# Final residual add moved into the last output phase, and layer normalisation split into four pieces pipelined across GpSimd, ScalarE, VectorE and the store queue

A Trainium2 kernel in raw Bass, reviewed for correctness before it was run.

## The reference

~~~python
import numpy as np
import jax
import jax.numpy as jnp
def _softmax(x, axis=-1):
    return jax.nn.softmax(x, axis=axis)
def _gelu(x):
    return jax.nn.gelu(x, approximate=True)
def _silu(x):
    return jax.nn.silu(x)
def _sigmoid(x):
    return jax.nn.sigmoid(x)
def _layernorm(x, axis=-1, eps=1e-05):
    m = jnp.mean(x, axis=axis, keepdims=True)
    v = jnp.var(x, axis=axis, keepdims=True)
    return (x - m) / jnp.sqrt(v + eps)
def _scatter_add(tgt, idx, src, axis=0):
    return tgt.at[idx].add(src)
def _segment_sum(src, seg, n):
    return jax.ops.segment_sum(src, seg, n)
kernel_name = 'mk_gnn_resnorm_d1_gnn_r8_9a40d8'
def setup_inputs(seed: int=0):
    np.random.seed(seed)
    _w = jnp.asarray
    def _rec_inputs():
        import jax
        import jax.numpy as jnp
        _gk = jax.random.key(seed)
        x = -0.0004942 + 1 * jax.random.normal(jax.random.fold_in(_gk, 1), (6250, 128), jnp.float32)
        src = jax.random.randint(jax.random.fold_in(_gk, 2), (100000,), 0, 6250, jnp.int32)
        dst = jax.random.randint(jax.random.fold_in(_gk, 3), (100000,), 0, 6250, jnp.int32)
        _o = jnp.argsort(dst, stable=True)
        src = src[_o]
        dst = dst[_o]
        edge_type_6 = jax.random.randint(jax.random.fold_in(_gk, 12), (100000,), 0, 6, jnp.int32)
        node_type_3 = jax.random.randint(jax.random.fold_in(_gk, 13), (6250,), 0, 3, jnp.int32)
        return (x, src, dst, edge_type_6, node_type_3)
    x, src, dst, edge_type_6, node_type_3 = _rec_inputs()
    def _L0_gnn_setup():
        import jax, jax.numpy as jnp
        import numpy as np
        N, E, D_IN, H, HD = (3750, 30000, 128, 4, 32)
        NT, ET, L = (3, 6, 5)
        D = H * HD
        def typed_linear(x, types, W):
            out = jnp.zeros((x.shape[0], W.shape[-1]), x.dtype)
            for t in range(W.shape[0]):
                out = out + jnp.where((types == t)[:, None], x @ W[t], jnp.float32(0.0))
            return out
        def typed_linear_heads(xe, types, W):
            out = jnp.zeros(xe.shape, xe.dtype)
            for t in range(W.shape[1]):
                yt = jnp.einsum('ehd,hdo->eho', xe, W[:, t])
                out = out + jnp.where((types == t)[:, None, None], yt, jnp.float32(0.0))
            return out
        def hgt_conv(x, src, dst, ntype, etype, Wk, Wq, Wv, Wa, pri, att, msg, skip):
            n = x.shape[0]
            k = typed_linear(x, ntype, Wk).reshape(n, H, HD)
            q = typed_linear(x, ntype, Wq).reshape(n, H, HD)
            v = typed_linear(x, ntype, Wv).reshape(n, H, HD)
            kw = typed_linear_heads(k[src], etype, att)
            a = jnp.sum(kw * q[dst], axis=-1) * pri[:, etype].T / np.float32(np.sqrt(HD))
            amax = jax.ops.segment_max(a, dst, num_segments=n)
            amax = jnp.where(jnp.isfinite(amax), amax, jnp.float32(0.0))
            ae = jnp.exp(a - amax[dst])
            w = ae / jax.ops.segment_sum(ae, dst, num_segments=n)[dst]
            m = typed_linear_heads(v[src], etype, msg) * w[:, :, None]
            h = jax.ops.segment_sum(m, dst, num_segments=n).reshape(n, D)
            h = typed_linear(h, ntype, Wa)
            alpha = jax.nn.sigmoid(skip)[ntype][:, None]
            return h * alpha + x * (jnp.float32(1.0) - alpha)
        key = jax.random.key(seed)
        ks = jax.random.split(key, 12)
        s_in = np.float32(1.0 / np.sqrt(D_IN))
        s_d = np.float32(1.0 / np.sqrt(D))
        s_hd = np.float32(1.0 / np.sqrt(HD))
        return dict(x=jax.random.normal(ks[0], (N, D_IN), jnp.float32), Wk=jax.random.normal(ks[1], (L, NT, D_IN, D), jnp.float32) * s_in, Wq=jax.random.normal(ks[2], (L, NT, D_IN, D), jnp.float32) * s_in, Wv=jax.random.normal(ks[3], (L, NT, D_IN, D), jnp.float32) * s_in, Wa=jax.random.normal(ks[4], (L, NT, D, D), jnp.float32) * s_d, rel_pri=jnp.ones((L, H, ET), jnp.float32), rel_att=jax.random.normal(ks[5], (L, H, ET, HD, HD), jnp.float32) * s_hd, rel_msg=jax.random.normal(ks[6], (L, H, ET, HD, HD), jnp.float32) * s_hd, skip=jnp.ones((L, NT), jnp.float32), src=jax.random.randint(ks[7], (E,), 0, N, jnp.int32), dst=jax.random.randint(ks[8], (E,), 0, N, jnp.int32), ntype=jax.random.randint(ks[9], (N,), 0, NT, jnp.int32), etype=jax.random.randint(ks[10], (E,), 0, ET, jnp.int32))
    _L0_gnn_all = _L0_gnn_setup()
    _L0_gnn_in = {k: v for k, v in _L0_gnn_all.items() if k in ('Wk', 'Wq', 'Wv', 'Wa', 'rel_pri', 'rel_att', 'rel_msg', 'skip')}
    del _L0_gnn_all
    return {'x': x, 'src': src, 'dst': dst, 'edge_type_6': edge_type_6, 'node_type_3': node_type_3, 'L0_gnn_Wk': _L0_gnn_in['Wk'], 'L0_gnn_Wq': _L0_gnn_in['Wq'], 'L0_gnn_Wv': _L0_gnn_in['Wv'], 'L0_gnn_Wa': _L0_gnn_in['Wa'], 'L0_gnn_rel_pri': _L0_gnn_in['rel_pri'], 'L0_gnn_rel_att': _L0_gnn_in['rel_att'], 'L0_gnn_rel_msg': _L0_gnn_in['rel_msg'], 'L0_gnn_skip': _L0_gnn_in['skip']}
def reference(x, src, dst, edge_type_6, node_type_3, L0_gnn_Wk, L0_gnn_Wq, L0_gnn_Wv, L0_gnn_Wa, L0_gnn_rel_pri, L0_gnn_rel_att, L0_gnn_rel_msg, L0_gnn_skip):
    import jax
    import jax.numpy as jnp
    def _L0_gnn_ref(x, Wk, Wq, Wv, Wa, rel_pri, rel_att, rel_msg, skip, src, dst, ntype, etype):
        import jax, jax.numpy as jnp
        import numpy as np
        N, E, D_IN, H, HD = (3750, 30000, 128, 4, 32)
        NT, ET, L = (3, 6, 5)
        D = H * HD
        def typed_linear(x, types, W):
            out = jnp.zeros((x.shape[0], W.shape[-1]), x.dtype)
            for t in range(W.shape[0]):
                out = out + jnp.where((types == t)[:, None], x @ W[t], jnp.float32(0.0))
            return out
        def typed_linear_heads(xe, types, W):
            out = jnp.zeros(xe.shape, xe.dtype)
            for t in range(W.shape[1]):
                yt = jnp.einsum('ehd,hdo->eho', xe, W[:, t])
                out = out + jnp.where((types == t)[:, None, None], yt, jnp.float32(0.0))
            return out
        def hgt_conv(x, src, dst, ntype, etype, Wk, Wq, Wv, Wa, pri, att, msg, skip):
            n = x.shape[0]
            k = typed_linear(x, ntype, Wk).reshape(n, H, HD)
            q = typed_linear(x, ntype, Wq).reshape(n, H, HD)
            v = typed_linear(x, ntype, Wv).reshape(n, H, HD)
            kw = typed_linear_heads(k[src], etype, att)
            a = jnp.sum(kw * q[dst], axis=-1) * pri[:, etype].T / np.float32(np.sqrt(HD))
            amax = jax.ops.segment_max(a, dst, num_segments=n)
            amax = jnp.where(jnp.isfinite(amax), amax, jnp.float32(0.0))
            ae = jnp.exp(a - amax[dst])
            w = ae / jax.ops.segment_sum(ae, dst, num_segments=n)[dst]
            m = typed_linear_heads(v[src], etype, msg) * w[:, :, None]
            h = jax.ops.segment_sum(m, dst, num_segments=n).reshape(n, D)
            h = typed_linear(h, ntype, Wa)
            alpha = jax.nn.sigmoid(skip)[ntype][:, None]
            return h * alpha + x * (jnp.float32(1.0) - alpha)
        h = x
        for l in range(L):
            h = hgt_conv(h, src, dst, ntype, etype, Wk[l], Wq[l], Wv[l], Wa[l], rel_pri[l], rel_att[l], rel_msg[l], skip[l])
        return h
    x = _layernorm(x + _L0_gnn_ref(x, L0_gnn_Wk, L0_gnn_Wq, L0_gnn_Wv, L0_gnn_Wa, L0_gnn_rel_pri, L0_gnn_rel_att, L0_gnn_rel_msg, L0_gnn_skip, src, dst, node_type_3, edge_type_6), axis=-1)
    return x
_drawn_inputs = setup_inputs
def setup_inputs(seed=0):
    import zlib
    import numpy as np
    out = dict(_drawn_inputs(seed))
    spreads = {'L0_gnn_rel_pri': (1.0, 0.6), 'L0_gnn_skip': (1.0, 0.6)}
    factors = {'L0_gnn_Wk': 8.0,
     'L0_gnn_Wq': 8.0,
     'L0_gnn_Wv': 8.0,
     'L0_gnn_Wa': 8.0,
     'L0_gnn_rel_att': 8.0,
     'L0_gnn_rel_msg': 8.0}
    for name, (base, spread) in spreads.items():
        noise = np.random.default_rng([zlib.crc32(name.encode()), seed]).standard_normal(out[name].shape)
        drawn = base * np.exp(spread * noise) if base else spread * noise
        out[name] = jnp.asarray(drawn.astype(out[name].dtype))
    for name, factor in factors.items():
        out[name] = (out[name] * factor).astype(out[name].dtype)
    return out
~~~

## The kernel before

This version passed the check below.

Parts that the change does not touch are left out, as marked.

~~~python
from contextlib import ExitStack
import concourse.bass as bass
from concourse import mybir
F32 = mybir.dt.float32
BF16 = mybir.dt.bfloat16
I32 = mybir.dt.int32
ALU = mybir.AluOpType
ACT = mybir.ActivationFunctionType
AX = mybir.AxisListType.X
P = 128
N, E, D, H, HD = 6250, 100000, 128, 4, 32
NT, ET, L = 3, 6, 5
TILES = -(-N // P)
LAST = N - (TILES - 1) * P
CHUNKS = -(-E // P)
CB = -(-CHUNKS // P)
STEPS = CHUNKS + TILES - 1
QUADS = -(-STEPS // 4)
SP_ = 4 * QUADS
BS, BQ = 32, 8
BLOCKS = QUADS // BQ
assert BLOCKS * BQ == QUADS and BS * H == P and BS == 4 * BQ
RING = 2 * BQ
LAG = BQ + 4
ITERS = (QUADS - 2 * RING) // RING
assert QUADS == 2 * RING + ITERS * RING
TU = 8
TITERS = (TILES - 1 - 2 * TU) // TU
assert TILES == 2 * TU + TITERS * TU + 1
ROW = 2 * D
AW = D + H
BIG = 1.5e38
NO_DST = 30000.0
EPS = 1e-5
R4 = D // 32
def gnn(nc, x, src, dst, etype, ntype, Wk, Wq, Wv, Wa, pri, att, msg, skip, out):
    table = nc.dram_tensor("table", (TILES * P * ET, ROW), F32, kind="Internal").ap()
    table_tiles = table.rearrange("(t p e) c -> t p (e c)", p=P, e=ET)
    with ExitStack() as ctx:
        def sb(name, shape, dt=F32):
            return ctx.enter_context(nc.sbuf_tensor(name, shape, dt))
        def sem(name):
            return ctx.enter_context(nc.semaphore(name))
        ps = ctx.enter_context(nc.psum_tensor("ps", [P, 8, 512], F32))
# ... lines 45 to 100 left out
        fade = sb("fade", [P, H])
        flat = rows[:].rearrange("p a b c -> p (a b c)")
        off = [0]
        def carve(*shape):
            n = 1
            for v in shape:
                n *= v
            v = flat[:, off[0]:off[0] + n]
            off[0] += n
            assert off[0] <= RING * 4 * ROW
# ... lines 111 to 119 left out
        s_load = sem("graph_loaded")
        s_x = sem("x_loaded")
        s_pool0 = sem("constants_ready")
        s_pre = sem("prepare_dve")
# ... lines 124 to 141 left out
        s_hn = sem("denominators_ready")
        s_g = sem("wa_product")
        s_h = sem("h_updated")
        s_gath = [sem(f"gathered{i}") for i in range(RING)]
        s_idx = sem("indices_ready")
        s_oh = [sem(f"onehot_ready{i}") for i in range(2)]
        s_ohp = sem("onehot_transposed")
        s_ohT = sem("onehot_copied")
        s_qe = sem("q_expanded")
        s_dot = sem("dots_done")
        s_wm = sem("weighted_ready")
        s_ohf = sem("onehot32_ready")
        s_agg = sem("summed")
        s_add = sem("accumulated")
        s_smp = sem("softmax_products")
        s_smd = sem("softmax_dve")
        s_sme = sem("exp_done")
        s_act = sem("gates_and_roots")
        s_out = sem("out_stored")
        def positions(eng, body):
            for k in range(RING):
                body(k, k, 0, k // BQ)
            with eng.Fori(0, ITERS) as it:
                for k in range(RING):
                    body(it * RING + (RING + k), k, it + 1, it * 2 + (2 + k // BQ))
            for q in range(QUADS - RING, QUADS + LAG + 1):
                body(q, q % RING, q // RING, q // BQ)
        def tiles(eng, body):
            for k in range(TU):
                body(k, k % 2, k // 2)
            with eng.Fori(0, TITERS) as it:
                for k in range(TU):
                    body(it * TU + (TU + k), k % 2, it * (TU // 2) + (TU + k) // 2)
            for k in range(TILES - TU - 1, TILES):
                body(k, k % 2, k // 2)
        def stores_before(l, b, pair):
            return (l * (TILES - TILES // 2 if b == 0 else TILES // 2) + pair) * 16
        def at(i, n=1):
            return bass.ds(i, n)
# ... lines 181 to 185 left out
        def is_first(v, n=1):
            return isinstance(v, int) and v < n
        def beyond(v, total=QUADS):
            return isinstance(v, int) and v >= total
        def summed(q):
            a = q - LAG
            return None if is_first(a, 0) or beyond(a) else a
        def piece(slot, n):
            k = slot % BQ
            return (None, None) if k > 3 or is_first(n) or beyond(n - 1, BLOCKS) else (k, n - 1)
        def is_last(v, total):
            return isinstance(v, int) and v == total - 1
        def hold(eng, semaphore, value):
            eng.wait_ge(semaphore, value)
            eng.sem_inc(s_held, 1)
        def end_phase(eng, number):
            eng.drain().then_inc(s_phase, 1)
            hold(eng, s_phase, 5 * number)
        PER = 3
        def number(l, k):
            return 2 + l * PER + k
        def layers(eng, edges_, output_, project_, last=None):
            end_phase(eng, 1)
            project_(0, 0)
            end_phase(eng, 2)
            def one(l):
                edges_(l)
                end_phase(eng, number(l, 1))
                output_(l)
                end_phase(eng, number(l, 2))
            with eng.Fori(0, L - 1) as l:
                one(l)
                project_(l + 1, 1)
                end_phase(eng, number(l, 3))
            one(L - 1)
            if last:
                last()
        def tr_base(l, out_):
            return l * (2 * TILES) + (TILES if out_ else 0)
        SM = 4
        raw_dst = flat[:, 8192:8192 + CB * P]
        dst_f = flat[:, 8192 + CB * P:8192 + 2 * CB * P]
        step_dst = flat[:, 8192 + 2 * CB * P:8192 + 2 * CB * P + SP_]
        raw_src = flat[:, 11264:11264 + CB * P]
        idx_f = flat[:, 11264 + CB * P:11264 + 2 * CB * P]
        iota_s = flat[:, 13312:13312 + SP_]
        step_chunk = flat[:, 13312 + SP_:13312 + 2 * SP_]
        def prep_arrays():
            return ((dst_f.rearrange("p (k c) -> p k c", k=CB), 0),
                    (idx_f.rearrange("p (k c) -> p k c", k=CB), 1))
        def prep_sel(kb):
            return flat[:, 1024 + kb * SP_:1024 + (kb + 1) * SP_]
        def prep_dst():
            return step_dst
        block = ctx.enter_context(nc.Block())
        @block.sync
        def _(sp):
            full = (E // P) // P
            rest = E // P - full * P
            tail = E - (E // P) * P
            for a, b in ((dst, 0), (src, 1), (etype, 2)):
                v = (raw_dst, raw_src, flat[:, 0:CB * P])[b]
                v = v.bitcast(I32).rearrange("p (k c) -> p k c", k=CB)
                sp.wait_ge(s_pool0, 3)
                sp.dma_start(v[:, 0:full, :], a[0:full * P * P].rearrange("(k p c) -> p k c", p=P, c=P)
                             ).then_inc(s_load, 16)
                sp.dma_start(v[0:rest, full, :],
                             a[full * P * P:(full * P + rest) * P].rearrange("(p c) -> p c", c=P)
                             ).then_inc(s_load, 16)
                sp.dma_start(v[rest:rest + 1, full, 0:tail],
                             a[E - tail:E].rearrange("(p c) -> p c", p=1)).then_inc(s_load, 16)
            nt_raw = oh[:].rearrange("p a b c -> p (a b c)").bitcast(I32)[:, 0:TILES]
            sp.dma_start(nt_raw[:, 0:TILES - 1],
                         ntype[0:(TILES - 1) * P].rearrange("(t p) -> p t", p=P),
                         allow_slow_non_contiguous=True).then_inc(s_load, 16)
            sp.dma_start(nt_raw[0:LAST, TILES - 1:TILES],
                         ntype[(TILES - 1) * P:N].rearrange("(p t) -> p t", t=1)).then_inc(s_load, 16)
            sp.dma_start(alpha[:, :, 0:NT], skip.rearrange("(o l) t -> o l t", o=1).broadcast_to((P, L, NT))
                         ).then_inc(s_load, 16)
            sp.dma_start(h[:, 0:TILES - 1, :], x[0:(TILES - 1) * P, :].rearrange("(t p) c -> p t c", p=P)
                         ).then_inc(s_x, 16)
            sp.dma_start(h[0:LAST, TILES - 1, :], x[(TILES - 1) * P:N, :]).then_inc(s_x, 16)
            sp.wait_ge(s_x, 32)
            def weights(l):
                for w, d in ((wk, Wk), (wq, Wq), (wv, Wv)):
# ... lines 271 to 273 left out
                for hh in range(H):
                    a, b = HD * hh, HD * hh + HD
                    for w, d in ((attw, att), (msgw, msg)):
                        sp.dma_start(w[a:b, :, :],
                                     d[at(l), hh, :, :, :].rearrange("l t i o -> (l i) t o")).then_inc(s_w, 16)
                sp.dma_start(priw[:], pri[at(l), :, :].broadcast_to((P, H, ET))).then_inc(s_w, 16)
            WN = 16 * (3 * R4 + 2 * H + 1)
            def wa_load(l):
                for r in range(R4):
                    sp.dma_start(wa[32 * r:32 * r + 32, :, :],
                                 Wa[at(l), :, r:D:R4, :].rearrange("l t i o -> (l i) t o")).then_inc(s_wa, 16)
            def types_load():
                whole = (TILES - 1) * P
                sp.dma_start(type_row[:, 0:whole].bitcast(I32),
                             ntype[0:whole].rearrange("(o n) -> o n", o=1).broadcast_to((P, whole))
                             ).then_inc(s_types, 16)
                sp.dma_start(type_row[:, whole:N].bitcast(I32),
                             ntype[whole:N].rearrange("(o n) -> o n", o=1).broadcast_to((P, LAST))
                             ).then_inc(s_types, 16)
            def edges_(l):
                wa_load(l)
                hold(sp, s_wa, l * (16 * R4) + 16 * R4)
                if not isinstance(l, int):
                    weights(l + 1)
                    hold(sp, s_w, l * WN + 2 * WN)
            def output_(l):
                if not isinstance(l, int):
                    types_load()
            def project_(l, later):
                if not later:
                    types_load()
                def body(t, b, pair):
                    hold(sp, s_tabk, l * TILES + t + 1)
                    hold(sp, s_tabv, l * TILES + t + 1)
                    sp.dma_start(table_tiles[at(t), :, :].rearrange("t p c -> (t p) c"),
                                 tab[:, b].rearrange("p e c -> p (e c)")).then_inc(s_tabst[b], 16)
                tiles(sp, body)
                for b in range(2):
                    n = TILES - TILES // 2 if b == 0 else TILES // 2
                    hold(sp, s_tabst[b], l * (n * 16) + n * 16)
            sp.wait_ge(s_pool0, 3)
            weights(0)
            sp.wait_ge(s_w, WN)
            def last():
                xin = flat[:, 0:TILES * D].rearrange("p (t c) -> p t c", t=TILES)
                sp.dma_start(xin[:, 0:TILES - 1, :],
                             x[0:(TILES - 1) * P, :].rearrange("(t p) c -> p t c", p=P)).then_inc(s_x, 16)
                sp.dma_start(xin[0:LAST, TILES - 1, :], x[(TILES - 1) * P:N, :]).then_inc(s_x, 16)
                sp.wait_ge(s_h, L * TILES + 1)
                sp.dma_start(out[0:(TILES - 1) * P, :].rearrange("(t p) c -> p t c", p=P),
                             h[:, 0:TILES - 1, :]).then_inc(s_out, 16)
                sp.dma_start(out[(TILES - 1) * P:N, :], h[0:LAST, TILES - 1, :]).then_inc(s_out, 16)
                sp.wait_ge(s_out, 32)
            layers(sp, edges_, output_, project_, last)
        @block.gpsimd
        def _(pool):
            pool.memset(raw_dst[:, (CB - 1) * P:CB * P].bitcast(I32),
                        int(NO_DST)).then_inc(s_pool0, 1)
            pool.memset(raw_src[:, (CB - 1) * P:CB * P].bitcast(I32), 0)
            pool.memset(flat[:, (CB - 1) * P:CB * P].bitcast(I32), 0)
            pool.memset(h[:, TILES - 1, :], 0.0)
            pool.memset(oh[:].rearrange("p a b c -> p (a b c)").bitcast(I32)[:, TILES - 1:TILES], 0)
            pool.drain().then_inc(s_pool0, 2)
            pool.memset(ones[:], 1.0)
            pool.memset(zeros[:], 0.0)
            pool.iota(iota_n[:], [[1, P]], base=0, channel_multiplier=0,
                      allow_small_or_imprecise_dtypes=True)
            pool.iota(iota_nb[:], [[1, P]], base=0, channel_multiplier=0,
                      allow_small_or_imprecise_dtypes=True)
            pool.iota(iota_p[:], [[0, 1]], base=0, channel_multiplier=1,
                      allow_small_or_imprecise_dtypes=True)
            pool.iota(iota_s, [[1, SP_]], base=0,
                      channel_multiplier=0, allow_small_or_imprecise_dtypes=True)
            pool.drain().then_inc(s_pool0, 1)
            def edges_(l):
                def body(q, slot, use, n):
                    if beyond(q):
                        return
                    if not is_first(q, RING):
                        hold(pool, s_wm, l * QUADS + q - (RING - 1))
                    half = slot // BQ
                    if is_first(q):
                        pool.tensor_copy(idx_now[:], idx[:, 0:2 * BS].rearrange("p (a c) -> p a c", a=2))
                        pool.drain()
                    if slot % BQ == 0 and not is_first(q, RING):
                        hold(pool, s_idx, l * (BLOCKS - 2) + n - 1)
                    for j in range(4):
                        c = 4 * (slot % BQ) + j
                        pool.indirect_dma_start(
                            out=rows[:, slot, j, :], out_offset=None, in_=table,
                            in_offset=bass.IndirectOffsetOnAxis(ap=idx_now[:, half, c:c + 1], axis=0)
                        ).then_inc(s_gath[slot], 16)
                positions(pool, body)
            def output_(l):
                hold(pool, s_hn, l + 1)
                def body(t, b, pair):
                    if not is_first(t, 2):
                        hold(pool, s_tr, tr_base(l, 1) + t - 1)
                    pool.tensor_tensor(staged[:, b, :].rearrange("p (r h c) -> p h c r", r=R4, h=H),
                                       acc[:, at(t), 0:D].rearrange("p a (h c r) -> p (a h) c r", h=H, r=R4),
                                       rden[:, at(t), :].rearrange("p a (h c r) -> p (a h) c r", c=1, r=1
                                                                   ).broadcast_to((P, H, HD // R4, R4)), ALU.mult)
                    pool.drain().then_inc(s_hm, 1)
                tiles(pool, body)
            def project_(l, later):
                def body(t, b, pair):
                    if not is_first(t, 2):
                        hold(pool, s_tr, tr_base(l, 0) + t - 1)
                    pool.tensor_copy(staged[:, b, :].rearrange("p (r i) -> p r i", r=R4),
                                     h[:, at(t), :].rearrange("p a (i r) -> p r (a i)", r=R4))
                    pool.drain().then_inc(s_hm, 1)
                tiles(pool, body)
            layers(pool, edges_, output_, project_)
        @block.tensor
        def _(pe):
            cnt = prod[:, 0, 0:TILES]
            pe.wait_ge(s_pre, 1)
            pe.matmul(ps[0:TILES - 1, 0, 0:1], cnt[:, 1:TILES], ones[:, 0:1], start=True,
                      stop=True).then_inc(s_prepe, 1)
            pe.wait_ge(s_pre, 2)
            below = wmsg[:].rearrange("p a b c -> p (a b c)")[0:TILES - 1, 0:SP_]
            for k in range(2):
                last = pe.matmul(ps[:, k, 0:SP_ // 2], ones[0:TILES - 1, :],
                                 below[:, k * (SP_ // 2):(k + 1) * (SP_ // 2)], start=True, stop=True)
            last.then_inc(s_prepe, 1)
            pe.wait_ge(s_pre, 3)
            for a, (arr, _) in enumerate(prep_arrays()):
                for k in range(2):
                    for kb in range(CB):
                        last = pe.matmul(ps[:, 2 + 2 * a + k, 0:SP_ // 2], arr[:, kb, :],
                                         prep_sel(kb)[:, k * (SP_ // 2):(k + 1) * (SP_ // 2)],
# ... lines 405 to 412 left out
            last.then_inc(s_prepe, 1)
            for a, v in enumerate((acc_, qn)):
                pe.wait_ge(s_pre, 5 + a)
                v = v[:].rearrange("p t c -> p (t c)")
                for n in range(BLOCKS):
                    pe.transpose(psf[:, n * P:(n + 1) * P], v[:, n * P:(n + 1) * P], ident[:])
                if a == 0:
                    pe.matmul(ps[:, 7, 0:BLOCKS], prod[:, 1, P:2 * P], dloc[:, 0:BLOCKS * BS:BS], start=True, stop=True)
                pe.drain().then_inc(s_prepe, 1)
            def project_(l, later):
                def go(t, b):
                    if not is_first(t, 2):
# ... lines 425 to 427 left out
                def products(t, b):
                    o = 1 - b
                    pe.wait_ge(s_kvT, l * TILES + t)
                    if not is_first(t, 2):
                        pe.wait_ge(s_tabk, l * TILES + t - 1)
                        pe.wait_ge(s_tabv, l * TILES + t - 1)
                    for a, w in enumerate((attw, msgw)):
                        for hh in range(H):
                            last = pe.matmul(ps[:, 4 + hh, a * ET * HD:(a + 1) * ET * HD],
# ... lines 437 to 440 left out
                def body(t, b, pair):
                    if is_first(t):
                        go(0, 0)
                    if not is_last(t, TILES):
                        go(t + 1, 1 - b)
                    pe.wait_ge(s_hmT, tr_base(l, 0) + t + 1)
                    if not is_first(t, 2):
                        pe.wait_ge(s_kvT, l * TILES + t - 1)
                        pe.wait_ge(s_qn, l * TILES + t - 1)
                    for a, w in enumerate((wk, wv)):
                        for t3 in range(NT):
                            pe.matmul(ps[:, 2 + b, a * P:(a + 1) * P], w[:, t3, :], hmT[:, b, t3, :],
# ... lines 453 to 461 left out
                tiles(pe, body)
            def output_(l):
                def go(t, b):
                    if not is_first(t, 2):
# ... lines 466 to 468 left out
                def body(t, b, pair):
# ... lines 470 to 474 left out
                    if not is_first(t, 2):
                        pe.wait_ge(s_h, l * TILES + t - 1)
                    pe.matmul(ps[:, 2 + b, 0:NT * D], aggT[:, b, :], wa[:].rearrange("p t c -> p (t c)"),
                              start=True, stop=True).then_inc(s_g, 1)
                tiles(pe, body)
            def edges_(l):
                def turn_onehot(q, b, pair):
                    pe.wait_ge(s_oh[b], l * (QUADS // 2) + pair + 1)
# ... lines 483 to 549 left out
        def _(act):
            def project_(l, later):
                def v_half(t, b, pair):
                    act.wait_ge(s_tabp, l * TILES + t + 1)
# ... lines 554 to 561 left out
                def body(t, b, pair):
# ... lines 563 to 568 left out
                    if not is_first(t):
                        v_half(t - 1, 1 - b, pair - 1 + b)
                    if is_last(t, TILES):
                        v_half(t, b, pair)
                tiles(act, body)
            def output_(l):
                def body(t, b, pair):
                    act.wait_ge(s_tr, tr_base(l, 1) + t + 1)
# ... lines 577 to 579 left out
                tiles(act, body)
            def edges_(l):
                squares = prod[:, 1, :].bitcast(BF16).rearrange("p (u c) -> p u c", u=2)
                def onehot(out_, q, b, turn, used=None):
                    if isinstance(q, int):
                        act.drain()
                    for j in range(4):
# ... lines 587 to 593 left out
                def body(q, slot, use, n):
# ... lines 595 to 600 left out
                        if not is_first(q, 2):
                            act.wait_ge(s_qe, l * QUADS + q - 1)
                        act.copy(ohT[:, b].rearrange("p s c -> p (s c)"),
                                 ps[:, 0, :].bitcast(BF16)[:, 0:4 * P]).then_inc(s_ohT, 1)
                    k, m = piece(slot, n)
                    if k == 3:
                        act.wait_ge(s_smd, l * (SM * BLOCKS) + SM * m + 3)
                        act.activation(fade4[:, 1, :], fade4[:, 0, :], ACT.Exp)
                        act.activation(aT[:], aT[:], ACT.Exp).then_inc(s_sme, 1)
                    if b == 0 and not beyond(q + 2):
                        onehot(oh, q + 2, b, turn).then_inc(s_oh[b], 1)
                    a = summed(q + 1)
                    if a is not None:
                        onehot(ohf, a, 1 - b, turn + 1 + b, None if is_first(a, 2) else l * QUADS + a - 1).then_inc(s_ohf, 1)
                positions(act, body)
            act.wait_ge(s_load, 16 * 12)
            act.activation(beta[:, :, 0:NT], alpha[:, :, 0:NT], ACT.Exp, scale=-1.0).then_inc(s_act, 1)
            def last():
                act.wait_ge(s_smd, L * SM * BLOCKS + 1)
                act.activation(prod[:, 0, 0:TILES], prod[:, 1, 0:TILES], ACT.Sqrt).then_inc(s_act, 1)
            layers(act, edges_, output_, project_, last)
        @block.vector
        def _(dve):
            f2 = "p a b c -> p (a b c)"
            half = SP_ // 2
            dve.wait_ge(s_pool0, 4)
            dve.tensor_scalar(ident[:], iota_n[:], iota_p[:], None, ALU.is_equal)
            dve.tensor_scalar(identb[:], iota_n[:], iota_p[:], None, ALU.is_equal)
            for e, lane in enumerate((0, P - 1)):
                dve.tensor_scalar(pick[:, e, :], iota_p[:].broadcast_to((P, 4)), float(lane), None, ALU.is_equal)
            dve.wait_ge(s_load, 16 * 12)
            (dstf, _), (idxf, _) = prep_arrays()
            dve.tensor_copy(dstf, raw_dst.bitcast(I32).rearrange("p (k c) -> p k c", k=CB))
            dve.scalar_tensor_tensor(
                out=idxf, in0=raw_src.bitcast(I32).rearrange("p (k c) -> p k c", k=CB),
                scalar=float(ET), in1=flat[:, 0:CB * P].bitcast(I32).rearrange("p (k c) -> p k c", k=CB),
                op0=ALU.mult, op1=ALU.add)
            dve.drain()
            scratch = wmsg[:].rearrange(f2)[:, 0:CB * P]
            for t in range(1, TILES):
                dve.tensor_scalar(scratch.rearrange("p (k c) -> p k c", k=CB), dstf, float(P * t), None,
                                  ALU.is_lt, ALU.add, accum_out=prod[:, 0, t:t + 1])
                if t < TILES - 1:
                    dve.drain()
            dve.drain().then_inc(s_pre, 1)
            T1 = TILES - 1
            whole = prod[0:T1, 1, 0:1].bitcast(I32)
            rank = prod[0:T1, 1, 1:2]
            dve.wait_ge(s_prepe, 1)
            dve.tensor_copy(whole, ps[0:T1, 0, 0:1])
            dve.drain()
            dve.tensor_scalar(whole, whole, 7, None, ALU.arith_shift_right)
            dve.drain()
            dve.tensor_scalar(rank, whole, float(CHUNKS - 1), None, ALU.min)
            dve.drain()
            dve.tensor_tensor(rank, rank, iota_p[0:T1, :], ALU.add)
            dve.drain()
            dve.tensor_scalar(wmsg[:].rearrange(f2)[0:T1, 0:SP_], iota_s[0:T1, :], rank, None, ALU.is_gt)
# ... lines 659 to 662 left out
            dve.tensor_copy(two(tile_of[:]), ps[0:1, 0:2, 0:half])
            dve.tensor_tensor(two(step_chunk), two(iota_s), ps[:, 0:2, 0:half], ALU.subtract)
            dve.drain()
            for kb in range(CB):
                dve.tensor_scalar(prep_sel(kb), step_chunk, float(-P * kb), iota_p[:], ALU.add, ALU.is_equal)
            dve.drain().then_inc(s_pre, 1)
            dve.wait_ge(s_prepe, 3)
# ... lines 670 to 672 left out
            dve.scalar_tensor_tensor(out=two(dloc[:]), in0=ps[:, 0:2, 0:half], scalar=float(-P),
                                     in1=two(prep_dst()), op0=ALU.mult, op1=ALU.add)
            def repeated(v):
                return v[:, 0:4 * QUADS].rearrange("p (s h) -> p s h", h=1).broadcast_to((P, 4 * QUADS, H))
            dstr, dlocr = (v[:].rearrange("p t c -> p (t c)")[:, 0:BLOCKS * P].rearrange("p (s h) -> p s h", h=H)
                           for v in (acc_, qn))
            dve.tensor_scalar(prod[:, 1, P:2 * P], ones[:], ident[:, 0:1], None, ALU.mult)
            dve.tensor_copy(dstr, repeated(prep_dst()))
            dve.drain()
            dve.tensor_copy(dlocr, repeated(dloc[:]))
            dve.drain().then_inc(s_pre, 1)
            def to_cap(o, v):
                return dve.tensor_scalar(o, v, 2 * BIG, -BIG, ALU.mult, ALU.add)
            dve.wait_ge(s_prepe, 4)
            first = flat[0:H, 0:SP_]
            last_ = flat[0:H, 1024:1024 + SP_]
            one = flat[0:H, 2048:2048 + SP_]
            same = flat[0:H, 3072:3072 + SP_]
# ... lines 691 to 705 left out
            NB = BLOCKS * P
# ... lines 707 to 734 left out
            gate = prod[:, 1, 16:16 + L * NT].rearrange("p (l t) -> p l t", l=L)
            dve.wait_ge(s_act, 1)
            dve.tensor_scalar(gate, beta[:, :, 0:NT], 1.0, None, ALU.add)
            dve.drain()
# ... lines 739 to 748 left out
            dve.tensor_scalar(beta[:], alpha[:], -1.0, 1.0, ALU.mult, ALU.add)
            def project_(l, later):
                dve.tensor_scalar(priw[:], priw[:], float(HD) ** -0.5, None, ALU.mult)
                dve.memset(type_row[:, N:TILES * P].bitcast(I32), 0)
# ... lines 753 to 785 left out
                tiles(dve, body)
            def output_(l):
                dve.tensor_scalar(rden, acc[:, :, D:AW], 0.5, None, ALU.max)
                dve.tensor_tensor(share, tmask[:], alpha[:, at(l), :].rearrange("p a (t c) -> p (a t) c", c=1
# ... lines 790 to 797 left out
                def body(t, b, pair):
                    hrow = h[:, at(t), :].rearrange("p a c -> p (a c)")
                    dve.wait_ge(s_g, l * TILES + t + 1)
                    for t3 in range(NT):
# ... lines 802 to 804 left out
                        if t3 < NT - 1:
                            dve.drain()
                    last.then_inc(s_h, 1)
                tiles(dve, body)
            def edges_(l):
                def onehot(q, b):
                    for j in range(4):
# ... lines 812 to 814 left out
                def softmax_piece(k, n, par):
# ... lines 816 to 862 left out
                    if k == 3:
                        dve.tensor_copy(weight[:, par, :], ps[:, 1, P:2 * P])
                        dve.scalar_tensor_tensor(
                            out=fade[:], in0=ps[:, 1, 2 * P:2 * P + H],
                            scalar=meets[:, 0, at(n)], in1=meets[:, 1, at(n)].broadcast_to((P, H)),
                            op0=ALU.mult, op1=ALU.add)
                    dve.drain().then_inc(s_smd, 1)
                def body(q, slot, use, n):
                    b = slot % 2
# ... lines 872 to 876 left out
                    if a is not None:
# ... lines 878 to 882 left out
                        dve.tensor_tensor(
                            wmsg[:, b, :, 0:D].rearrange("p s (h c) -> p s h c", h=H),
                            rows[:, aslot, :, D:ROW].rearrange("p s (h c) -> p s h c", h=H),
                            w.rearrange("p s (h c) -> p s h c", c=1).broadcast_to((P, 4, H, HD)), ALU.mult)
                        dve.tensor_copy(wmsg[:, b, :, D:AW], w).then_inc(s_wm, 1)
                    if slot % BQ == 2 and not is_first(n) and not beyond(n + 1, BLOCKS):
                        dve.tensor_copy(idx_now[:, 1 - slot // BQ, :], idx[:, at((n + 1) * BS, BS)]).then_inc(s_idx, 1)
                    if b == 1 and not beyond(q + 2):
                        dve.wait_ge(s_ohp, l * QUADS + q + 1)
                        onehot(q + 2, b).then_inc(s_oh[b], 1)
# ... lines 893 to 895 left out
                    def add_window(i):
                        if c is not None:
                            window = acc_[:, at(ts[2 * i], 2), :].rearrange("p a c -> p (a c)")
                            dve.tensor_tensor(window, window, ps[:, 4 + 2 * (1 - b) + i, 0:2 * AW], ALU.add)
                    if not beyond(q):
                        dve.wait_ge(s_qe, l * QUADS + q + 1)
                        dve.wait_ge(s_gath[slot], (l * (QUADS // RING) + use) * 64 + 64)
                        dve.tensor_tensor(prod[:, 0, :].rearrange("p (s c) -> p s c", s=4),
                                          ps[:, 2 + b, :].rearrange("p (s c) -> p s c", s=4),
                                          rows[:, slot, :, 0:D], ALU.mult)
                    if c is not None:
                        dve.wait_ge(s_agg, l * QUADS + c + 1)
                    add_window(0)
                    dve.drain()
                    if not beyond(q):
                        dve.tensor_reduce(score[:, slot // BQ, (slot % BQ) * 4 * H:(slot % BQ + 1) * 4 * H
                                                ].rearrange("p (s h) -> p s h", h=H),
                                          prod[:, 0, :].rearrange("p (s h c) -> p s h c", s=4, h=H),
                                          AX, ALU.add).then_inc(s_dot, 1)
                    add_window(1)
                    if c is None:
                        dve.drain()
                    else:
                        dve.drain().then_inc(s_add, 1)
                    if a is not None and aslot % BQ == 0 and not is_first(a):
                        t0 = tiles_of(a, mybir.EngineType.DVE)[0]
                        msgs = acc[:, at(t0), 0:D].rearrange("p a (h c) -> p (a h) c", h=H)
                        exps = acc[:, at(t0), D:AW].rearrange("p a h -> p (a h)")
                        dve.tensor_tensor(msgs, msgs, fade[:].rearrange("p (h c) -> p h c", c=1
                                                                       ).broadcast_to((P, H, HD)), ALU.mult)
                        dve.tensor_tensor(exps, exps, fade[:], ALU.mult)
                        dve.drain()
                    k, m = piece(slot, n)
                    if k is not None:
                        softmax_piece(k, m, 1 - slot // BQ)
                positions(dve, body)
            def last():
                xin = flat[:, 0:TILES * D].rearrange("p (t c) -> p t c", t=TILES)
                stat = prod[:, 1, 0:TILES]
                bc = stat.rearrange("p (t c) -> p t c", c=1).broadcast_to((P, TILES, D))
                dve.wait_ge(s_x, 64)
                dve.tensor_tensor(h[:, 0:TILES - 1, :], h[:, 0:TILES - 1, :], xin[:, 0:TILES - 1, :], ALU.add)
                dve.tensor_tensor(h[0:LAST, TILES - 1, :], h[0:LAST, TILES - 1, :], xin[0:LAST, TILES - 1, :], ALU.add)
                dve.drain()
                dve.tensor_reduce(stat, h[:], AX, ALU.add)
                dve.drain()
                dve.tensor_scalar(stat, stat, 1.0 / D, None, ALU.mult)
                dve.drain()
                dve.tensor_tensor(h[:], h[:], bc, ALU.subtract)
                dve.drain()
                dve.tensor_tensor(acc[:, :, 0:D], h[:], h[:], ALU.mult)
                dve.drain()
                dve.tensor_reduce(stat, acc[:, :, 0:D], AX, ALU.add)
                dve.drain()
                dve.tensor_scalar(stat, stat, 1.0 / D, EPS, ALU.mult, ALU.add)
                dve.drain().then_inc(s_smd, 1)
                dve.wait_ge(s_act, 2)
                dve.reciprocal(stat, prod[:, 0, 0:TILES])
                dve.drain()
                dve.tensor_tensor(h[:], h[:], bc, ALU.mult)
                dve.drain().then_inc(s_h, 1)
            layers(dve, edges_, output_, project_, last)
_INS = ['x', 'src', 'dst', 'edge_type_6', 'node_type_3', 'L0_gnn_Wk', 'L0_gnn_Wq', 'L0_gnn_Wv', 'L0_gnn_Wa',
        'L0_gnn_rel_pri', 'L0_gnn_rel_att', 'L0_gnn_rel_msg', 'L0_gnn_skip']
def kernel(**inputs):
    import numpy as _np
    import concourse.bacc as _bacc
    from concourse import mybir as _mybir
    from concourse.bass_utils import run_bass_kernel_spmd as _run
    nc = _bacc.Bacc("TRN2", target_bir_lowering=False, num_devices=1)
    arrays, args = {}, []
    for name in _INS:
        a = _np.ascontiguousarray(inputs[name])
        arrays[f"in_{name}"] = a
        args.append(nc.dram_tensor(f"in_{name}", a.shape, _mybir.dt.from_np(a.dtype), kind="ExternalInput").ap())
    args.append(nc.dram_tensor("out_0", (N, D), _mybir.dt.float32, kind="ExternalOutput").ap())
    gnn(nc, *args)
    r = _run(nc, [arrays], core_ids=[0])
    return r.results[0]["out_0"]
~~~

## The change

The change shortens the kernel's tail. The original `x` is loaded into a free part of `rows` during the last layer's output phase, and GpSimd adds it to each tile of `h` eight tiles behind its own staging work. The closing layer norm then runs in four ranges of tiles: VectorE centres rows and finishes variances, ScalarE squares and takes roots, GpSimd scales, and SP stores each range as soon as it is ready. Seven new semaphores link the stages.

~~~diff
--- before.py
+++ after.py
@@ -156,8 +156,15 @@
         s_smp = sem("softmax_products")
         s_smd = sem("softmax_dve")
         s_sme = sem("exp_done")
         s_act = sem("gates_and_roots")
+        s_xadd = sem("residual_added")
+        s_cent = sem("rows_centred")
+        s_sq = sem("squares_ready")
+        s_var = sem("variances_ready")
+        s_root = sem("roots_ready")
+        s_inv = sem("inverse_roots_ready")
+        s_norm = sem("rows_normalised")
         s_out = sem("out_stored")
         def positions(eng, body):
             for k in range(RING):
                 body(k, k, 0, k // BQ)
@@ -236,8 +243,11 @@
         def prep_sel(kb):
             return flat[:, 1024 + kb * SP_:1024 + (kb + 1) * SP_]
         def prep_dst():
             return step_dst
+        xin = flat[:, 10000:10000 + TILES * D].rearrange("p (t c) -> p t c", t=TILES)
+        BEHIND = TU
+        NORM = ((0, 13), (13, 25), (25, 37), (37, TILES))
         block = ctx.enter_context(nc.Block())
         @block.sync
         def _(sp):
             full = (E // P) // P
@@ -298,8 +308,12 @@
                     hold(sp, s_w, l * WN + 2 * WN)
             def output_(l):
                 if not isinstance(l, int):
                     types_load()
+                else:
+                    sp.dma_start(xin[:, 0:TILES - 1, :],
+                                 x[0:(TILES - 1) * P, :].rearrange("(t p) c -> p t c", p=P)).then_inc(s_x, 16)
+                    sp.dma_start(xin[0:LAST, TILES - 1, :], x[(TILES - 1) * P:N, :]).then_inc(s_x, 16)
             def project_(l, later):
                 if not later:
                     types_load()
                 def body(t, b, pair):
@@ -314,17 +328,15 @@
             sp.wait_ge(s_pool0, 3)
             weights(0)
             sp.wait_ge(s_w, WN)
             def last():
-                xin = flat[:, 0:TILES * D].rearrange("p (t c) -> p t c", t=TILES)
-                sp.dma_start(xin[:, 0:TILES - 1, :],
-                             x[0:(TILES - 1) * P, :].rearrange("(t p) c -> p t c", p=P)).then_inc(s_x, 16)
-                sp.dma_start(xin[0:LAST, TILES - 1, :], x[(TILES - 1) * P:N, :]).then_inc(s_x, 16)
-                sp.wait_ge(s_h, L * TILES + 1)
-                sp.dma_start(out[0:(TILES - 1) * P, :].rearrange("(t p) c -> p t c", p=P),
-                             h[:, 0:TILES - 1, :]).then_inc(s_out, 16)
+                for k, (t0, t1) in enumerate(NORM):
+                    sp.wait_ge(s_norm, k + 1)
+                    whole = min(t1, TILES - 1)
+                    sp.dma_start(out[t0 * P:whole * P, :].rearrange("(t p) c -> p t c", p=P),
+                                 h[:, t0:whole, :]).then_inc(s_out, 16)
                 sp.dma_start(out[(TILES - 1) * P:N, :], h[0:LAST, TILES - 1, :]).then_inc(s_out, 16)
-                sp.wait_ge(s_out, 32)
+                sp.wait_ge(s_out, 16 * len(NORM) + 16)
             layers(sp, edges_, output_, project_, last)
         @block.gpsimd
         def _(pool):
             pool.memset(raw_dst[:, (CB - 1) * P:CB * P].bitcast(I32),
@@ -365,16 +377,29 @@
                         ).then_inc(s_gath[slot], 16)
                 positions(pool, body)
             def output_(l):
                 hold(pool, s_hn, l + 1)
+                def residual(t):
+                    hold(pool, s_h, l * TILES + t + 1)
+                    n = LAST if is_last(t, TILES) else P
+                    hrow = h[0:n, at(t), :].rearrange("p a c -> p (a c)")
+                    pool.tensor_tensor(hrow, hrow, xin[0:n, at(t), :].rearrange("p a c -> p (a c)"), ALU.add)
+                    pool.drain().then_inc(s_xadd, 1)
                 def body(t, b, pair):
+                    if isinstance(l, int) and not is_first(t, BEHIND):
+                        if is_last(t, TILES - 1) or is_first(t, BEHIND + 1):
+                            hold(pool, s_x, 64)
+                        residual(t - BEHIND)
                     if not is_first(t, 2):
                         hold(pool, s_tr, tr_base(l, 1) + t - 1)
                     pool.tensor_tensor(staged[:, b, :].rearrange("p (r h c) -> p h c r", r=R4, h=H),
                                        acc[:, at(t), 0:D].rearrange("p a (h c r) -> p (a h) c r", h=H, r=R4),
                                        rden[:, at(t), :].rearrange("p a (h c r) -> p (a h) c r", c=1, r=1
                                                                    ).broadcast_to((P, H, HD // R4, R4)), ALU.mult)
                     pool.drain().then_inc(s_hm, 1)
+                    if isinstance(l, int) and is_last(t, TILES):
+                        for k in range(TILES - BEHIND, TILES):
+                            residual(k)
                 tiles(pool, body)
             def project_(l, later):
                 def body(t, b, pair):
                     if not is_first(t, 2):
@@ -382,9 +407,16 @@
                     pool.tensor_copy(staged[:, b, :].rearrange("p (r i) -> p r i", r=R4),
                                      h[:, at(t), :].rearrange("p a (i r) -> p r (a i)", r=R4))
                     pool.drain().then_inc(s_hm, 1)
                 tiles(pool, body)
-            layers(pool, edges_, output_, project_)
+            def last():
+                for k, (t0, t1) in enumerate(NORM):
+                    pool.wait_ge(s_inv, k + 1)
+                    pool.tensor_tensor(h[:, t0:t1, :], h[:, t0:t1, :],
+                                       prod[:, 1, t0:t1].rearrange("p (t c) -> p t c", c=1
+                                                                   ).broadcast_to((P, t1 - t0, D)), ALU.mult)
+                    pool.drain().then_inc(s_norm, 1)
+            layers(pool, edges_, output_, project_, last)
         @block.tensor
         def _(pe):
             cnt = prod[:, 0, 0:TILES]
             pe.wait_ge(s_pre, 1)
@@ -615,10 +647,13 @@
                 positions(act, body)
             act.wait_ge(s_load, 16 * 12)
             act.activation(beta[:, :, 0:NT], alpha[:, :, 0:NT], ACT.Exp, scale=-1.0).then_inc(s_act, 1)
             def last():
-                act.wait_ge(s_smd, L * SM * BLOCKS + 1)
-                act.activation(prod[:, 0, 0:TILES], prod[:, 1, 0:TILES], ACT.Sqrt).then_inc(s_act, 1)
+                for k, (t0, t1) in enumerate(NORM):
+                    act.wait_ge(s_cent, k + 1)
+                    act.activation(acc[:, t0:t1, 0:D], h[:, t0:t1, :], ACT.Square).then_inc(s_sq, 1)
+                    act.wait_ge(s_var, k + 1)
+                    act.activation(prod[:, 0, t0:t1], prod[:, 1, t0:t1], ACT.Sqrt).then_inc(s_root, 1)
             layers(act, edges_, output_, project_, last)
         @block.vector
         def _(dve):
             f2 = "p a b c -> p (a b c)"
@@ -929,32 +964,34 @@
                     if k is not None:
                         softmax_piece(k, m, 1 - slot // BQ)
                 positions(dve, body)
             def last():
-                xin = flat[:, 0:TILES * D].rearrange("p (t c) -> p t c", t=TILES)
-                stat = prod[:, 1, 0:TILES]
-                bc = stat.rearrange("p (t c) -> p t c", c=1).broadcast_to((P, TILES, D))
-                dve.wait_ge(s_x, 64)
-                dve.tensor_tensor(h[:, 0:TILES - 1, :], h[:, 0:TILES - 1, :], xin[:, 0:TILES - 1, :], ALU.add)
-                dve.tensor_tensor(h[0:LAST, TILES - 1, :], h[0:LAST, TILES - 1, :], xin[0:LAST, TILES - 1, :], ALU.add)
-                dve.drain()
-                dve.tensor_reduce(stat, h[:], AX, ALU.add)
-                dve.drain()
-                dve.tensor_scalar(stat, stat, 1.0 / D, None, ALU.mult)
-                dve.drain()
-                dve.tensor_tensor(h[:], h[:], bc, ALU.subtract)
-                dve.drain()
-                dve.tensor_tensor(acc[:, :, 0:D], h[:], h[:], ALU.mult)
-                dve.drain()
-                dve.tensor_reduce(stat, acc[:, :, 0:D], AX, ALU.add)
-                dve.drain()
-                dve.tensor_scalar(stat, stat, 1.0 / D, EPS, ALU.mult, ALU.add)
-                dve.drain().then_inc(s_smd, 1)
-                dve.wait_ge(s_act, 2)
-                dve.reciprocal(stat, prod[:, 0, 0:TILES])
-                dve.drain()
-                dve.tensor_tensor(h[:], h[:], bc, ALU.mult)
-                dve.drain().then_inc(s_h, 1)
+                def centred(k, t0, t1):
+                    stat = prod[:, 1, t0:t1]
+                    dve.wait_ge(s_xadd, t1)
+                    dve.tensor_reduce(stat, h[:, t0:t1, :], AX, ALU.add)
+                    dve.drain()
+                    dve.tensor_scalar(stat, stat, 1.0 / D, None, ALU.mult)
+                    dve.drain()
+                    dve.tensor_tensor(h[:, t0:t1, :], h[:, t0:t1, :],
+                                      stat.rearrange("p (t c) -> p t c", c=1).broadcast_to((P, t1 - t0, D)),
+                                      ALU.subtract)
+                    dve.drain().then_inc(s_cent, 1)
+                def variance(k, t0, t1):
+                    stat = prod[:, 1, t0:t1]
+                    dve.wait_ge(s_sq, k + 1)
+                    dve.tensor_reduce(stat, acc[:, t0:t1, 0:D], AX, ALU.add)
+                    dve.drain()
+                    dve.tensor_scalar(stat, stat, 1.0 / D, EPS, ALU.mult, ALU.add)
+                    dve.drain().then_inc(s_var, 1)
+                    dve.wait_ge(s_root, k + 1)
+                    dve.reciprocal(stat, prod[:, 0, t0:t1])
+                    dve.drain().then_inc(s_inv, 1)
+                for k, (t0, t1) in enumerate(NORM):
+                    centred(k, t0, t1)
+                    if k > 0:
+                        variance(k - 1, *NORM[k - 1])
+                variance(len(NORM) - 1, *NORM[-1])
             layers(dve, edges_, output_, project_, last)
 _INS = ['x', 'src', 'dst', 'edge_type_6', 'node_type_3', 'L0_gnn_Wk', 'L0_gnn_Wq', 'L0_gnn_Wv', 'L0_gnn_Wa',
         'L0_gnn_rel_pri', 'L0_gnn_rel_att', 'L0_gnn_rel_msg', 'L0_gnn_skip']
 def kernel(**inputs):
~~~

## The check

The check is the build for the chip, then a run in the instruction-level simulator with its race detector on. The run must end, and the outputs must be finite and agree with the reference within bounds. The ways it can end:

A. it passes
B. a data race: two accesses to the same memory (SBUF, PSUM or DRAM) that nothing orders, a PSUM bank conflict among them
C. a semaphore race: a wait that different increments can meet, or an increment or clear that is not ordered with a wait and can change what the wait sees
D. deadlock or hang: instructions wait on each other for ever, whether the build finds the cycle, the simulator stops, or the run times out
E. NaN or inf turns up in an output or on the way
F. wrong values: finite, but they differ from the reference by more than the check allows
G. a read of memory that was never written or still holds another tile's data, or an access out of bounds
H. the build refuses the kernel: no space, an operand or instruction that the hardware rules do not allow, or a check of the builder such as low-precision accumulation
I. the chip stops the program with an error

## The review, before the run

The constants are TILES = 49, LAST = 106, TU = BEHIND = 8 and TITERS = 4. `tiles()` therefore calls `body` with Python integers 0..7, then with register expressions for 8..39, then with integers 40..48.

**Least trusted: the load of `xin` against GpSimd's residual read.**
- SP writes `xin` by two DMAs in `output_` of the last layer, each raising `s_x` by 16, from 32 to 64. GpSimd reads `xin` in `residual` in the same phase, so no phase barrier stands between them. Only a wait for `s_x` at 64 can order the two.
- That wait is guarded by `if is_last(t, TILES - 1) or is_first(t, BEHIND + 1)`. Both helpers begin with `isinstance(v, int)`.
- The second test is meant for t = 8, but t = 8 is trip 0, k = 0 of the `Fori`, where t is `it * TU + (TU + k)`. That is not an int, so the test is false. Integers 0..7 were already excluded by `not is_first(t, BEHIND)`, and 40..48 are not below 9.
- The first test holds only at t = 47. The first `hold(pool, s_x, 64)` therefore comes just before `residual(39)`.
- Residuals 0..31 (inside the loop) and 32..38 (t = 40..46) read `xin` with only `hold(pool, s_h, l * TILES + t + 1)` before them. `s_h` comes from VectorE's output body, and nothing shown there waits for `s_x`.
- The Trainium skill's "DMA: Bandwidth & Descriptors" says landed data is known only from the full completion count. The load is about 3.1 MB, and a detector that follows ordering should report it even if the bytes arrive in time. If they do not, GpSimd adds old gathered rows.

**Checked and found safe.**
- Space: 10000 + 6272 = 16272, within the 16384 floats of `flat`. The carved buffers are partly hidden. `xin` must lie above those live in the output phase (`staged`, `aggT`, `rden`, `share`), which is plausible.
- Earlier use of `rows`: VectorE waited for every gather in `s_gath`, and `end_phase` separates the edge phase from the new load.
- Residual count: 32 from the loop, 9 from t = 40..48, then `range(41, 49)` gives 8. That is 49 increments of `s_xadd`, matching the last wait at t1 = 49.
- Deadlock in the output phase: at step t GpSimd waits for tile t − 8 of `h`, after staging through t − 1. PE's lookahead is about one tile, so progress continues.
- `h` tiles: GpSimd changes a tile only after its `s_h`. The phase barrier and `s_xadd` precede the norm.
- Norm order: VectorE runs c0, c1, v0, c2, v1, c3, v2, v3. ScalarE alternates square k and root k. `s_cent`, `s_sq`, `s_var`, `s_root` and `s_inv` each reach k + 1 before the matching wait, with no cycle.
- `prod[:, 1, t0:t1]` is disjoint between pieces. GpSimd reads piece k after the drained reciprocal, and nothing rewrites it.
- GpSimd rewrites `h` piece k only after `s_inv`, which follows `s_sq`, so ScalarE's read has finished.
- `acc` is overwritten by Square only after the phase barrier that ends its output readers.
- Stores: four pieces and the tail give 80, matching `16 * len(NORM) + 16`. The last piece clips to tile 48, and the 106-row tail follows `s_norm` at 4.
- Last tile: the residual touches only 106 partitions, so unwritten `xin` bytes are not read.
- GpSimd operands are all in SBUF, and the broadcast form was already used on that engine.
- Numerics: same mean, variance and epsilon, with ScalarE's Square in place of a multiply.

Chances: A 7%, B 84%, C 2%, D 2%, E 1%, F 2%, G 1%, H 1%, I 0%.

Forecast: B

## The result

The version failed with a data race.

~~~text
RaceCondition: Single-core race (core 0)
READ(rows) without proper synchronization with prior op WRITE(rows) that updates x_loaded to 48, but this READ only waited on x_loaded >= 32.
Prior Instruction I-683 :  SP DMACopy out=[dt.float32@rows_set+10000:[[16384, 128], [128, 48], [1, 128]]] in=[dt.float32@in_x_set:[[512, 32], [16384, 48], [1, 512]]] queue=qSPDynamicHW mode=Copy oob_is_err=True cce_op=AluOpType.bypass single_packet=False dst_dge_shape=(262144, 4, 512, 48, 1048576, 32, 0, 1) ant_dge_precooked=False  update:S[x_loaded]+=16
Current Instruction I-3010 :  PL TensorTensor out=[dt.float32@h_set:R[Pool_tmp_3015][[6272, 128], [1, 128]]] in=[dt.float32@h_set:R[Pool_tmp_3015][[6272, 128], [1, 128]], dt.float32@rows_set:R[Pool_tmp_3021][[16384, 128], [1, 128]]] op=AluOpType.add 
~~~

## The repair

A later version passed the same check. Against the failing version:

~~~diff
--- before.py
+++ after.py
@@ -373,27 +373,26 @@
                         c = 4 * (slot % BQ) + j
                         pool.indirect_dma_start(
                             out=rows[:, slot, j, :], out_offset=None, in_=table,
                             in_offset=bass.IndirectOffsetOnAxis(ap=idx_now[:, half, c:c + 1], axis=0)
                         ).then_inc(s_gath[slot], 16)
                 positions(pool, body)
             def output_(l):
                 hold(pool, s_hn, l + 1)
                 def residual(t):
+                    hold(pool, s_x, 64)
                     hold(pool, s_h, l * TILES + t + 1)
                     n = LAST if is_last(t, TILES) else P
                     hrow = h[0:n, at(t), :].rearrange("p a c -> p (a c)")
                     pool.tensor_tensor(hrow, hrow, xin[0:n, at(t), :].rearrange("p a c -> p (a c)"), ALU.add)
                     pool.drain().then_inc(s_xadd, 1)
                 def body(t, b, pair):
                     if isinstance(l, int) and not is_first(t, BEHIND):
-                        if is_last(t, TILES - 1) or is_first(t, BEHIND + 1):
-                            hold(pool, s_x, 64)
                         residual(t - BEHIND)
                     if not is_first(t, 2):
                         hold(pool, s_tr, tr_base(l, 1) + t - 1)
                     pool.tensor_tensor(staged[:, b, :].rearrange("p (r h c) -> p h c r", r=R4, h=H),
                                        acc[:, at(t), 0:D].rearrange("p a (h c r) -> p (a h) c r", h=H, r=R4),
                                        rden[:, at(t), :].rearrange("p a (h c r) -> p (a h) c r", c=1, r=1
                                                                    ).broadcast_to((P, H, HD // R4, R4)), ALU.mult)
                     pool.drain().then_inc(s_hm, 1)
                     if isinstance(l, int) and is_last(t, TILES):
~~~

## Which parts matter

Each of these was run through the same check:

- only the part of the repair at lines 382 to 382 (from `hold(pool, s_h, l * TILES + t + 1)`) of the failing version: passed the check
- only the part of the repair at lines 389 to 390 (from `if is_last(t, TILES - 1) or is_first(t, BEHIND + 1):`) of the failing version: failed with a data race, as before

## Why

The fault is the guard that decides where GpSimd waits for the second load of `x`:

`if is_last(t, TILES - 1) or is_first(t, BEHIND + 1):`
`hold(pool, s_x, 64)`

Both helpers begin with `isinstance(v, int)`. They therefore answer while the kernel is being built, and they are false for any trip index held in a register.

`tiles()` passes integers 0..7, then `it * TU + (TU + k)` inside a `Fori`, then integers 40..48. With `BEHIND` equal to `TU`, which is 8, the outer condition `not is_first(t, BEHIND)` drops 0..7. The inner `is_first(t, BEHIND + 1)` could then be true only for the integer 8. Trip 8 is `it` = 0, `k` = 0 of the loop, so its index is not an integer and the test is false. Integers 40..48 are too large for it.

`is_last(t, TILES - 1)` is true only at integer 47. The first wait for 64 is therefore issued just before `residual(39)`. Residuals 0..31 in the loop and 32..38 at trips 40..46 read `xin` without it. Those 39 tiles all lie in the part that the first DMA of 48 tiles writes.

The message agrees. The prior instruction writes `rows` at offset 10000 with 48 tiles and raises `x_loaded` to 48. Two DMAs at the start had already brought it to 32. The reader is a GpSimd add whose `h` and `rows` addresses come from registers, so it is one of the adds in the loop. Which of the eight unrolled copies it is cannot be read from the message.

GpSimd has no wait for `s_x` at 32 of its own in the code. The "waited on x_loaded >= 32" most likely reaches it from SP's `sp.wait_ge(s_x, 32)` through the phase barrier. The barrier before `output_` cannot cover the new DMAs, because SP issues them after it. `hold(pool, s_h, l * TILES + t + 1)` orders GpSimd after VectorE, and no VectorE line shown in that phase waits for `s_x`.

The repair puts `hold(pool, s_x, 64)` at the head of `residual`, so every read of `xin` has the wait before it, whatever form its index takes. The value is right: two DMAs at the start and two in the last layer's `output_` give 4 × 16 = 64. Only the call `one(L - 1)` has an integer `l`, so the second pair is issued once, and 64 means that all four have completed.

The runs of parts decide which lines matter. The added line alone passed. Removing the guarded wait alone failed with a data race as before, since it leaves GpSimd with no wait for 64 at all. Beside the added line, that removal only clears away a redundant wait.

This is a cure and does not merely silence the check: the wait asks for the producer's full count before the read. A single wait before `tiles(pool, body)` under `isinstance(l, int)` should order the reads too, at the cost of holding up the first staging work (not run).

The evidence does not settle whether the simulated bytes had landed when the add ran, or whether the output would have been wrong.

## On a chip

Harm on a chip is possible: by the Trainium skill's "DMA: Bandwidth & Descriptors", data is known to have landed only when the semaphore has its full count, so an early add would take whatever the gathers left in `rows` and give wrong residuals with no error. The first residual comes after GpSimd has staged eight tiles, so the bytes might often arrive in time; nothing shown measures that.

## The review in hindsight

The review was right in both letter and cause. The deciding step was "t = 8 is trip 0, k = 0 of the `Fori`, where t is `it * TU + (TU + k)`. That is not an int, so the test is false." It tried every index form that `tiles()` passes against the `isinstance` helpers, and so found that the first wait for 64 comes just before `residual(39)`.

It also looked for another ordering and found none: no phase barrier stands between load and read, and nothing shown behind `s_h` waits for `s_x`. The message confirms the pair it named, SP's load of `xin` and GpSimd's residual add.

One item was left as "plausible", the room for `xin` beside the carved buffers, which stand in lines left out. The repaired version keeps the same offset and passed.

## What to carry to other kernels

When a wait is guarded by a test on the trip index, list every form that the index takes, including the register form inside a device loop, and find the first trip on which the wait is really issued. A helper of the form `isinstance(v, int) and ...` is false throughout such a loop, so a first-use wait that needs it to be true on a trip inside the loop never appears. When a load is moved into the same phase as its reader, put the wait for the full DMA count beside the read; here that one line alone turned the failure into a pass.
